# A change to a kernel

A Trainium2 kernel in raw Bass. Each change is traced through the code before it is run; then its result is given, and at the end why.

## The inputs

From the reference program:

~~~python
kernel_name = 'mk_adaln_d1_jaxref_r4_dd7f69'
_drawn_inputs = setup_inputs
def setup_inputs(seed: int=0):
    np.random.seed(seed)
    _w = jnp.asarray
    def _L0_attn_setup():
        import jax, jax.numpy as jnp
        import numpy as np
        BH = 32
        BW = 32
        key = jax.random.key(seed)
        k1, k2, k3, k4 = jax.random.split(key, 4)
        B, S, K, N = (2, 512, 1024, 1024)
        data = jax.random.normal(k1, (B, S, K), dtype=jnp.float32)
        weight = jax.random.normal(k2, (N, K), dtype=jnp.float32) * 0.02
        bias = jax.random.normal(k3, (N,), dtype=jnp.float32) * 0.02
        Nb, Kb = (N // BH, K // BW)
        block_on = jax.random.uniform(k4, (Nb, Kb)) < 0.3
        mask = jnp.repeat(jnp.repeat(block_on, BH, axis=0), BW, axis=1).astype(jnp.int32)
        return {'data': data, 'mask': mask, 'weight': weight, 'bias': bias}
    _L0_attn_in = _L0_attn_setup()
    def _L0_ffn_setup():
        import jax, jax.numpy as jnp
        import numpy as np
        D_MODEL = 1024
        D_FF = 2752
        def _dequant_matmul(x, w_int, s):
            w = w_int.astype(jnp.float32) * s
            return x @ w.T
        key = jax.random.key(seed)
        ks = jax.random.split(key, 7)
        x = jax.random.normal(ks[0], (4, 512, D_MODEL), dtype=jnp.float32)
        gate_w = jax.random.randint(ks[1], (D_FF, D_MODEL), -128, 128, dtype=jnp.int32)
        up_w = jax.random.randint(ks[2], (D_FF, D_MODEL), -128, 128, dtype=jnp.int32)
        down_w = jax.random.randint(ks[3], (D_MODEL, D_FF), -128, 128, dtype=jnp.int32)
        gate_s = jax.random.uniform(ks[4], (D_FF, 1), dtype=jnp.float32) * 0.01
        up_s = jax.random.uniform(ks[5], (D_FF, 1), dtype=jnp.float32) * 0.01
        down_s = jax.random.uniform(ks[6], (D_MODEL, 1), dtype=jnp.float32) * 0.01
        return {'x': x, 'gate_w': gate_w, 'gate_s': gate_s, 'up_w': up_w, 'up_s': up_s, 'down_w': down_w, 'down_s': down_s}
    _L0_ffn_in = _L0_ffn_setup()
    _L0_c = _w((lambda *s: np.random.randn(*s).astype(np.float32) * 0.05)(1, 1024))
    _L0_wmod = _w((lambda *s: np.random.randn(*s).astype(np.float32) * 0.05)(1024, 6 * 1024) * 1024 ** (-0.5))
    _d = {'L0_attn_data': _L0_attn_in['data'], 'L0_attn_mask': _L0_attn_in['mask'], 'L0_attn_weight': _L0_attn_in['weight'], 'L0_attn_bias': _L0_attn_in['bias'], 'L0_ffn_gate_w': _L0_ffn_in['gate_w'], 'L0_ffn_gate_s': _L0_ffn_in['gate_s'], 'L0_ffn_up_w': _L0_ffn_in['up_w'], 'L0_ffn_up_s': _L0_ffn_in['up_s'], 'L0_ffn_down_w': _L0_ffn_in['down_w'], 'L0_ffn_down_s': _L0_ffn_in['down_s'], 'L0_c': _L0_c, 'L0_wmod': _L0_wmod}
    _x0 = _d['L0_attn_data']
    _d['L0_attn_data'] = jax.random.normal(jax.random.fold_in(jax.random.key(seed), 1), (1, 2048, 1024), dtype=_x0.dtype)
    del _x0
    return _d
def setup_inputs(seed=0):
    import zlib
    import numpy as np
    out = dict(_drawn_inputs(seed))
    spreads = {}
    factors = {'L0_attn_bias': 7.937}
    for name, (base, spread) in spreads.items():
        noise = np.random.default_rng([zlib.crc32(name.encode()), seed]).standard_normal(out[name].shape)
        drawn = base * np.exp(spread * noise) if base else spread * noise
        out[name] = jnp.asarray(drawn.astype(out[name].dtype))
    for name, factor in factors.items():
        out[name] = (out[name] * factor).astype(out[name].dtype)
    return out
~~~

## The kernel

This version passes the check below. Parts that the changes do not touch are left out, as marked.

~~~python
from contextlib import ExitStack
import concourse.bass as bass
from concourse import mybir
F32 = mybir.dt.float32
F16 = mybir.dt.float16
I32 = mybir.dt.int32
ALU = mybir.AluOpType
ACT = mybir.ActivationFunctionType
AXX = mybir.AxisListType.X
P = 128
EPS = 1e-5
GATE_FLOOR = 0.25
def adaln_kernel(nc, data, mask, weight, bias, gate_w, gate_s, up_w, up_s, down_w, down_s, c_in, wmod, out):
    T, D = data.shape[1], data.shape[2]
    F = gate_w.shape[0]
    Q = 32
    A = P // Q
    KT = D // P
    KA = D // A
    NT = T // P
    H = 512
    FT = F // P
    FL = F - FT * P
    FA = FT * Q
    assert FL == P // 2 and FT % 2 == 1 and D == 2 * H and KA == KT * Q and NT == 16 and FT == 21
    NB = D // Q
    FC = 3
# ... lines 28 to 34 stand in the diff
    NC = 7
    HE = NC * 2 * H
    B11, B21, T1, B22, T3, T2, T4 = range(NC)
# ... lines 38 to 40 left out
    x1_d = nc.dram_tensor("x1_scratch", (NT, P, D), F32).ap()
# ... lines 42 to 52 left out
    with ExitStack() as ctx:
        ctx.enter_context(nc.allow_non_contiguous_dma(reason="the scales of the weights, once, 22 KB"))
        def sem(name):
            return ctx.enter_context(nc.semaphore(name))
        small = ctx.enter_context(nc.sbuf_tensor("small", [P, SMALL], F32))
        ident = ctx.enter_context(nc.sbuf_tensor("ident", [P, P], F32))[:, :]
        WORK = nc.sbuf_bytes_remaining // 64 * 64
        work = ctx.enter_context(nc.sbuf_tensor("work", [P, WORK // 4], F32))
        def at(o, nbytes, dt=F32):
            assert o % 4 == 0 and nbytes % 4 == 0 and o + nbytes <= WORK, (o, nbytes, WORK)
            v = work[:, o // 4:(o + nbytes) // 4]
            return v if dt == F32 else v.bitcast(dt)
# ... lines 65 to 67 left out
        O_BC0 = 0
        O_WC = O_BC0 + NJ * 2 * HE
# ... lines 70 to 72 left out
        O_X = O_GBS + 4 * D
# ... lines 74 to 90 left out
        xt = [at(o + 4 * D * k, 4 * D) for k in range(2)]
        o += 2 * 4 * D
        O_XG = o
        xg = [at(o + 4 * D * k, 4 * D) for k in range(2)]
        o += 2 * 4 * D
        O_X1 = o
        x1 = [at(o + 4 * D * k, 4 * D) for k in range(2)]
        o += 2 * 4 * D
        O_Z1 = o
        z1, z2 = at(o, 4 * D), at(o + 4 * D, 4 * D)
        o += 2 * 4 * D
        O_HF = o
        hf = [at(o + 4 * D * k, 4 * D) for k in range(2)]
        o += 2 * 4 * D
        tb = at(o, 4 * D)
        o += 4 * D
        O_GA = o
        ga, gab = at(o, 4 * D), at(o + 4 * D, 4 * D)
# ... lines 109 to 128 left out
        QL = 2 * NT - 1
        HQ = H // 2
# ... lines 131 to 134 left out
        PIECE = KT * H
        unit16 = [at(4 * PIECE * k, 4 * PIECE) for k in range(5)]
        late = at(O_X + 4 * KT * D + 2 * 4 * D, 4 * PIECE)
        mid = at(O_Z1 + 4 * D, 4 * PIECE)
        o = 5 * 4 * PIECE
        msum = at(o, 4 * NB * KT)
        o += 4 * NB * KT
# ... lines 142 to 153 stand in the diff
            assert used[0] <= SMALL
            return small[:, used[0] - n:used[0]]
        NF = FT + 1
        cvec = cols(KT)
        csil = cols(KT)
        colm = cols(4 * KT)
        sgs = cols(NF)
# ... lines 161 to 169 stand in the diff
        two = cols(1)
        share = cols(1)
        bmx = cols(4)
        bma = cols(4)
        b1, g1, p1, s1, i1, b2, u2, p2, s2, i2 = (cols(1) for _ in range(10))
        pA = ctx.enter_context(nc.psum_tensor("pA", [P, 4, H], F32))
        pB = ctx.enter_context(nc.psum_tensor("pB", [P, 4, H], F32))
# ... lines 177 to 182 left out
        rowp = [pB[:, 2:4, :].rearrange("p h n -> p (h n)"), pB[:, 2:4, :].rearrange("p h n -> p (h n)")]
# ... lines 184 to 190 left out
        scales_loaded = sem("scales_loaded")
        bias_loaded = sem("bias_loaded")
        down_s_loaded = sem("down_s_loaded")
        piece_loaded = [sem(f"piece_loaded{m}") for m in range(12)]
        row_summed = sem("row_summed")
# ... lines 196 to 203 stand in the diff
        w_loaded = [sem(f"w_loaded{r}") for r in range(KT)]
        mask_summed = sem("mask_summed")
        mask_total = sem("mask_total")
        mask_bits = sem("mask_bits")
        w_masked = [sem(f"w_masked{r}") for r in range(KT)]
        w_turned = sem("w_turned")
        wT_ready = sem("wT_ready")
        cols1_ready = sem("cols1_ready")
# ... lines 212 to 214 left out
        bounds_in = sem("bounds_in")
        bounds_out = sem("bounds_out")
# ... lines 217 to 219 left out
        mv_done = [sem(f"mv_done{k}") for k in range(2)]
        ve_done = [sem(f"ve_done{k}") for k in range(2)]
        rstd_done = [sem(f"rstd_done{k}") for k in range(2)]
        z_done = [sem(f"z_done{k}") for k in range(2)]
# ... lines 224 to 226 left out
        xg_ready = sem("xg_ready")
        attn_done = sem("attn_done")
# ... lines 229 to 234 stand in the diff
        lo_ready = sem("lo_ready")
        stage_stored = sem("stage_stored")
# ... lines 237 to 263 left out
        scaled = sem("scaled")
        res_ready = sem("res_ready")
# ... lines 266 to 273 stand in the diff
        GROUPS += [(c, b) for c in range(SK, FT - SK) for b in range(2)]
        GROUPS += [(c, b) for b in range(2) for c in range(FT - SK, FT)]
        NG = len(GROUPS)
        TAIL_BEFORE = {GROUPS.index((FT - SK, 1)): 0, NG - 1: 1}
        NWC = 4
# ... lines 279 to 302 left out
            return n
        def trn_of(u):
# ... lines 305 to 325 stand in the diff
            eng.tensor_tensor(w, w, bits, ALU.mult).then_inc(w_masked[r], 1)
        def combos_of(t):
# ... lines 328 to 333 left out
        def _(sp):
            def load_x(t):
                sp.dma_start(xt[par(t)], x_v[t]).then_inc(x_loaded[par(t)], 16)
            def load_piece(m):
                if m in (4, 6):
                    sp.wait_ge(row_summed, m // 2 - 1)
                elif m in (5, 7):
# ... lines 341 to 352 stand in the diff
                kind, c, g = UNITS[u]
                s = u % 2
                if u >= 2:
                    sp.wait_ge(unit_turned, u - 1)
                for a in range(A):
                    rows = stg[s][Q * a:Q * (a + 1)]
                    if kind == "gu":
                        sp.dma_start(rows.rearrange("p (b k) -> p b k", b=A), gu_v[g][c, a]).then_inc(unit_loaded[s], 16)
# ... lines 361 to 373 left out
            load_piece(1)
            load_x(1)
            load_piece(2)
            load_piece(3)
            for g in range(2):
                for r in range(4 * g, 4 * g + 4):
# ... lines 380 to 401 stand in the diff
            for u in range(EARLY, EARLY + 2):
                load_unit(u)
            sp.wait_ge(attn_done, NT)
# ... lines 405 to 407 left out
            sp.wait_ge(lo_ready, NT)
            sp.wait_ge(hi_ready, NT)
# ... lines 410 to 427 left out
            load_h2(0)
            sp.wait_ge(p3_done, NG)
# ... lines 430 to 436 stand in the diff
                sp.dma_start(io[g % 4], x1_d[g // 2, :, (g % 2) * H:(g % 2 + 1) * H]).then_inc(x1_loaded[g % 4], 16)
            for g in range(4):
                load_x1(g)
            for g in range(2 * NT):
# ... lines 441 to 463 left out
        def _(pool):
# ... lines 465 to 479 left out
            def link(*ins):
                for i in ins:
                    i.then_inc(pool_step, 1)
                steps[0] += len(ins)
# ... lines 484 to 492 stand in the diff
            rstd_of(0, 0)
# ... lines 494 to 523 stand in the diff
                pool.wait_ge(sums_ready, 4 * n + 1)
                pool.tensor_tensor(b12, b12, b11, ALU.subtract).then_inc(sums_ready, 1)
                pool.wait_ge(sums_ready, 4 * n + 2)
                pool.tensor_tensor(t2, b22, b12, ALU.subtract).then_inc(sums_ready, 1)
                pool.wait_ge(sums_ready, 4 * n + 3)
                pool.wait_ge(hi_ready, r)
                pool.wait_ge(lo_ready, r)
                pool.tensor_tensor(b21, b21, t2, ALU.subtract).then_inc(sums_ready, 1)
            def pair_sums(c):
                w = wc[c % NWC]
                pool.wait_ge(unit_cast, UNITS.index(("gu", c, 1)) + 1)
                pool.tensor_tensor(w[:, S1], w[:, S3], w[:, A22], ALU.add).then_inc(pool_sum, 1)
                pool.wait_ge(pool_sum, 3 * c + 1)
                pool.tensor_tensor(w[:, S2], w[:, S1], w[:, A11], ALU.subtract).then_inc(pool_sum, 1)
                pool.tensor_tensor(w[:, S3], w[:, A11], w[:, S3], ALU.subtract).then_inc(pool_sum, 1)
# ... lines 539 to 567 stand in the diff
                    pool.wait_ge(x1_ready, t + 1)
# ... lines 569 to 577 stand in the diff
                c, b = GROUPS[g]
                pool.wait_ge((hi1_ready, hi2_ready)[half], g + 1)
# ... lines 580 to 613 left out
        def _(act):
# ... lines 615 to 627 stand in the diff
            act.wait_ge(acc_used, 2)
            act.activation(colm[:, 0:KT], colp[:, 0:KT], ACT.Copy).then_inc(cols1_ready, 1)
            act.activation(colm[:, KT:2 * KT], colp[:, KT:2 * KT], ACT.Copy, bias=1.0).then_inc(cols1_ready, 1)
            act.wait_ge(cols1_ready, 2)
            def shift_scale(dst, src, L):
                for c in range(KT):
                    last = act.activation(dst[:, c, :], src[:, c, :], ACT.Identity,
                                          scale=colm[:, (2 * L + 1) * KT + c:(2 * L + 1) * KT + c + 1],
                                          bias=colm[:, 2 * L * KT + c:2 * L * KT + c + 1])
                return last
            z1T_c = z1T.rearrange("p h (c t) -> p (h c) t", t=P)
            z2T_c = z2T.rearrange("p h (c t) -> p (h c) t", t=P)
# ... lines 640 to 650 left out
            for n in range(2 * KT):
                half, r = n % 2, TURNS[n // 2]
# ... lines 653 to 685 stand in the diff
                if kind == "gu":
                    if c == 0 and g == 0:
# ... lines 688 to 694 stand in the diff
                    dst = wc[c % NWC][:, (A11, S3)[g]:(A11, S3)[g] + 2]
                    act.activation(dst.rearrange("p m c f -> p (m c f)"), trn_of(u), ACT.Copy).then_inc(unit_cast, 1)
                elif kind == "tail":
                    act.wait_ge(p3_done, last_group_of(c - NWC) + 1)
                    act.activation(wc[c % NWC][:, 0:2].rearrange("p m c f -> p (m c f)"), trn_of(u), ACT.Copy)\
                       .then_inc(unit_cast, 1)
                else:
                    if dn_index[u]:
                        act.wait_ge(down_stored, 16 * dn_index[u])
                    if kind == "dn":
                        act.activation(dcast[:, 0:CF * P], trn_of(u)[:, 0:CF * P], ACT.Copy).then_inc(unit_cast, 1)
# ... lines 706 to 736 stand in the diff
            def take(dst, src):
                return act.activation(dst, src, ACT.Copy)
            def hi_of(g, half):
# ... lines 740 to 742 left out
                act.activation(h2o[g % 2][half][:, 0], up[half].rearrange("p (j t) -> p j t", j=NJ), ACT.Copy,
                               scale=1.0 / LO).then_inc((hi1_ready, hi2_ready)[half], 1)
            def silu_of(g, half):
                c, _ = GROUPS[g]
# ... lines 747 to 749 left out
            def tail_of(blk, half):
# ... lines 751 to 756 left out
                ps = tail_bank[half]
# ... lines 758 to 811 left out
        def _(pe):
            def transpose(L, t):
                z, dst, taken = ((z1, z1T, hT1_ready), (z2, z2T, hf_ready))[L]
                zc = z.rearrange("p (c k) -> p c k", c=KT)
                pe.wait_ge(z_done[L], t + 1)
                if t >= 1:
                    pe.wait_ge(taken, t)
                for c in range(KT):
                    last = pe.transpose(dst[:, c // 4, (c % 4) * P:(c % 4 + 1) * P], zc[:, c], ident)
                last.then_inc(t_done[L], 1)
            def attend(t, h, ks=range(KT)):
                if h == 0:
                    pe.wait_ge(hT1_ready, t + 1)
                    if t in (2, 3):
                        pe.wait_ge(evacuated, t - 1)
                    elif t >= 4:
                        pe.wait_ge(pair_free, t - 3)
                for c in ks:
                    last = pe.matmul(pA[:, 2 * par(t) + h, :], hT1[par(t)][:, c, :], wT[:, c, h * H:(h + 1) * H],
                                     start=(c == 0), stop=(c == KT - 1))
                if h == 1 and c == KT - 1:
                    last.then_inc(attn_done, 1)
# ... lines 834 to 844 left out
            def gate_row(v, dst):
                for h in range(2):
                    wait_summed(pe, 2 * v + h)
                for h in range(2):
                    last = pe.matmul(dst[:, h * H:(h + 1) * H], two.to_broadcast([P, P]), acc[v][:, h * H:(h + 1) * H],
                                     start=True, stop=True)
                last.then_inc(acc_used, 1)
# ... lines 852 to 857 left out
            def row_sum(v):
                pe.wait_ge(piece_loaded[2 * v], 16)
                w = mp[2 * v].rearrange("p (t n) -> p t n", t=KT)
                for t in range(KT):
                    last = pe.matmul(rowsum[v], csil[:, t:t + 1].to_broadcast([P, P]), w[:, t],
                                     start=(t == 0), stop=(t == KT - 1))
                last.then_inc(row_summed, 1)
            def turn_rows(n):
                r = TURNS[n]
                pe.wait_ge(w_masked[r], 1)
                for half in range(2):
                    if n:
                        pe.wait_ge(wT_ready, 2 * n + half - 1)
                    for c in range(4):
                        d = 4 * half + c
                        last = pe.transpose(turned[half][:, P * c:P * (c + 1)], wst[r][:, P * d:P * (d + 1)], ident)
                    last.then_inc(w_turned, 1)
# ... lines 875 to 883 left out
            for n in range(4):
# ... lines 885 to 901 stand in the diff
                if t <= LAST - 1:
# ... lines 903 to 913 stand in the diff
                    attend(t, 1)
                if t == 4:
# ... lines 916 to 923 stand in the diff
                    for c in range(KT // 2):
                        for s in range(2):
                            begin = first and i == 0 and c == 0 and s == 0
                            last = pe.matmul(ps, w[:, m, c], bc[b][:, mv_, s, c], start=begin,
                                             stop=(i == n - 1 and c == KT // 2 - 1 and s == 1), skip_group_check=True)
                last.then_inc(done, 1)
# ... lines 930 to 1021 left out
        def _(dve):
            steps = [0]
            def link(*ins):
                for i in ins:
                    i.then_inc(dve_step, 1)
                steps[0] += len(ins)
                dve.wait_ge(dve_step, steps[0])
            def stats(L, t, src):
# ... lines 1030 to 1045 stand in the diff
            def norm1(t):
                stats1(t)
# ... lines 1048 to 1062 stand in the diff
                dve.wait_ge(evacuated, t + 1)
                link(dve.tensor_tensor(x1[t], x1[t], ga, ALU.mult))
                finish(t)
            def turn_unit(u):
# ... lines 1067 to 1070 left out
                if kind in ("gu", "tail"):
                    if u == EARLY + 1:
                        dve.wait_ge(t_done[0], NT)
                    dve.transpose(trn_of(u).rearrange("p (c b i) -> p c b i", c=KT, b=A),
                                  s.rearrange("p (b c i) -> p c b i", b=A, c=KT)).then_inc(unit_turned, 1)
                elif kind == "dn":
                    n = A * CF * Q
                    dve.transpose(trn_of(u)[:, 0:n].rearrange("p (c b i) -> p c b i", c=CF, b=A),
                                  s[:, 0:n].rearrange("p (b c i) -> p c b i", b=A, c=CF)).then_inc(unit_turned, 1)
                else:
# ... lines 1081 to 1096 stand in the diff
                link(dve.tensor_scalar(dst.bitcast(I32), src.bitcast(I32), 0x7FFFFFFF, None, ALU.bitwise_and))
                link(dve.scalar_tensor_tensor(out=dst, in0=dst, scalar=2 * GATE_FLOOR, in1=tmp_row,
                                              op0=ALU.max, op1=ALU.mult))
            def sum_half(v, h):
                m = 2 * v + h
                dve.wait_ge(piece_loaded[m], 16)
                if v == 2:
                    dve.wait_ge(acc_used, 1)
                if v == 3:
                    dve.wait_ge(w_turned, KT)
# ... lines 1107 to 1120 stand in the diff
                    dve.tensor_reduce(msum[:, NB * r:NB * (r + 1)], mst[r].rearrange("p (b i) -> p b i", i=Q), AXX, ALU.add)\
                       .then_inc(mask_summed, 1)
                dve.wait_ge(mask_total, g + 1)
                dve.tensor_scalar(msum[:, 4 * NB * g:4 * NB * (g + 1)], sump[g], 0.0, None, ALU.is_gt)\
                   .then_inc(mask_bits, 1)
                dve.wait_ge(mask_bits, g + 1)
# ... lines 1127 to 1130 left out
            norm1(0)
            dve.wait_ge(silu_c_done, 1)
            sum_half(0, 1)
# ... lines 1134 to 1145 stand in the diff
                dve.wait_ge(ga_ready, 1)
            s_b, one_cb = colm[:, 2 * KT:3 * KT], colm[:, 3 * KT:4 * KT]
            def bound_of(k, v):
                m = mag[:, 0:v.shape[1]]
                link(dve.scalar_tensor_tensor(out=m, in0=v, scalar=-1.0, in1=v, op0=ALU.mult, op1=ALU.max))
                dve.tensor_reduce(bmx[:, k:k + 1], m, AXX, ALU.max).then_inc(bounds_in, 1)
                dve.wait_ge(bounds_in, (k + 2) % 4 + 1)
# ... lines 1153 to 1159 left out
            def scales():
# ... lines 1161 to 1176 left out
                dve.tensor_scalar(one_cb, one_cb, s1, None, ALU.mult).then_inc(cols2_ready, 1)
                dve.tensor_scalar(s_b, s_b, s1, None, ALU.mult).then_inc(cols2_ready, 1)
            def gate_b():
                dve.wait_ge(acc_used, 6)
                clamp_gate(gbs, gb_sign, rowp[1])
# ... lines 1182 to 1228 stand in the diff
            def hi_plus(dst, ps, snap):
                return dve.tensor_tensor(dst, ps, snap, ALU.add)
            def times(g, half):
                c, _ = GROUPS[g]
# ... lines 1233 to 1243 left out
            def tail_of(blk, half):
                n = 2 * blk + half
                lo_h, up_h = slice(0, FL), slice(FL, P)
                ps = tail_bank[half]
# ... lines 1248 to 1343 left out
~~~

## The check

Each version is built for the chip and then run in the instruction-level simulator with its race detector on. The run must end, and the outputs must be finite and agree with the reference within bounds. A version can fail by a data race, a semaphore race, a deadlock, NaN or inf, wrong values, a read of memory that it has not written, or a refusal by the build. The simulator fills memory that was never written with NaN and refuses most reads of bytes that still belong to an earlier tile. The race detector takes semaphore waits and drains, with what follows from them, as order. Queue order serves between TensorE's matmuls and transposes, except in the row-tile case below; on another engine it does not order a compute instruction's write after an earlier compute instruction's read, whatever the distance. It also counts as data races, when nothing orders them, two engines on one PSUM bank and 32-partition quadrant, reads included; two matmuls from different row tiles of one tiling mode into one bank and quadrant; and two Pool instructions in which different Q7 cores both read or both write the same 16 partitions, the cores being counted from each operand's start partition. A wait on an engine's compute instruction covers its earlier compute instructions. Most reads of SBUF or PSUM bytes last written under another tensor's name are refused, padding included.

## Change 1, to the kernel above

~~~diff
--- before.py
+++ after.py
@@ -28,7 +28,7 @@
     CF = FT // FC
     LO = 2048.0
     W_MAX = 128.0
-    SMALL = 208
+    SMALL = 224
     LAST = NT - 1
     NBLK = 2
     NJ = 4
@@ -142,12 +142,17 @@
         assert o + 2 * 4 * D <= O_GBS and O_X + 4 * KT * D + 2 * 4 * D + 4 * PIECE == O_R2
         mst = [b_[:, D * k:D * (k + 1)].bitcast(I32) for b_ in (late, unit16[4]) for k in range(4)]
         wst = [mid[:, D * k:D * (k + 1)] for k in range(4)] + [ga, gab] + [at(o + 4 * D * k, 4 * D) for k in range(2)]
-        mp = [unit16[k] for k in (0, 1, 2, 3, 0, 1, 2, 3, 4, 0)] + [at(O_WC, 4 * PIECE)] * 2
+        mp = [unit16[k] for k in (0, 1, 2, 3, 0, 1, 2, 3, 4, 0, 1)] + [at(O_WC, 4 * PIECE)]
         o = O_GA + 2 * 4 * D
         acc_a = at(o, 4 * D)
         blk1 = at(o + 4 * D, 4 * P)
         assert 4 * D <= 2 * D + 4 * H and 4 * P <= 2 * H
         acc = [acc_a, gbs, acc_a, hf[0], acc_a, gbs]
+        x1_late = [late[:, D * k:D * (k + 1)] for k in range(4)]
+        o = O_BC0 + 3 * 2 * HE
+        hf_late = [at(o + 4 * D * k, 4 * D) for k in range(2)]
+        tb_late = at(o + 2 * 4 * D, 4 * D)
+        assert 3 * 4 * D <= 2 * HE
         used = [0]
         def cols(n):
             used[0] += n
@@ -161,9 +166,9 @@
         sus = cols(NF)
         mag = cols(NF)
         bnst = [cols(12) for _ in range(2)]
-        mv = [[cols(2)] * 2, [cols(2), cols(2)]]
+        mv = [[cols(2)] * 6, [cols(2) for _ in range(6)]]
         ve = [cols(1) for _ in range(2)]
-        rstd = [[cols(1)] * 2, [cols(1), cols(1)]]
+        rstd = [[cols(1)] * 6, [cols(1) for _ in range(6)]]
         mhalf = cols(1)
         eps = cols(1)
         one = cols(1)
@@ -196,8 +201,6 @@
         row_copied = sem("row_copied")
         evacuated = sem("evacuated")
         dve_summed = sem("dve_summed")
-        pool_summed = sem("pool_summed")
-        piece_scaled = sem("piece_scaled")
         acc_used = sem("acc_used")
         cols2_copied = sem("cols2_copied")
         m_loaded = [sem(f"m_loaded{r}") for r in range(KT)]
@@ -229,6 +232,7 @@
         pair_free = sem("pair_free")
         x1_ready = sem("x1_ready")
         x1_stored = [sem(f"x1_stored{k}") for k in range(2)]
+        x1_late_stored = sem("x1_late_stored")
         hf_ready = sem("hf_ready")
         sums_ready = sem("sums_ready")
         hi_ready = sem("hi_ready")
@@ -266,8 +270,7 @@
         x1_loaded = [sem(f"x1_loaded{k}") for k in range(4)]
         res_stored = [sem(f"res_stored{k}") for k in range(4)]
         last_stored = sem("last_stored")
-        DVE_SUMMED = {1: 1, 3: 2, 4: 3, 5: 4, 6: 6, 8: 8, 10: 9, 11: 10}
-        POOL_SUMMED = {7: 2, 9: 4}
+        SUMMED = [1, 3, 4, 5, 6, 7, 8, 9, 10, 11]
         TURNS = [0, 2, 1, 3, 4, 6, 5, 7]
         SK = 3
         GROUPS = [(c, b) for b in range(2) for c in range(SK)]
@@ -305,21 +308,24 @@
             return trn_b if u >= EARLY and u % 2 else trn_a
         dn_index = {u: n for n, u in enumerate(w for w in range(NUNIT) if UNITS[w][0] in ("dn", "dnl"))}
         TAIL_UNIT = [k[0] for k in UNITS].index("tail")
+        MID = {3: 0, 6: 1, 7: 3, 8: 5, 9: 6, **{t: t - 2 for t in range(10, NT + 1)}}
+        END = {6: 2, 7: 4, 9: 7}
+        SUMS_AT = {6: 1, 7: 3, 8: 5, 10: 7, **{t: t - 2 for t in range(11, LAST + 1, 2)}}
         NCONST = 13
         block = ctx.enter_context(nc.Block())
         def par(t):
             return t % 2
-        def halves_of(v, h, src):
-            if v in (0, 1, 2, 5):
-                return [(acc[v][:, h * H:(h + 1) * H], src)]
-            by_tile = acc[v].rearrange("p (c a i) -> p a c i", c=KT, a=A)
-            return [(by_tile[:, 2 * h + k], src[:, k * KA:(k + 1) * KA].rearrange("p (c i) -> p c i", c=KT))
-                    for k in range(A // 2)]
+        def place(t):
+            return t if t < 6 else t % 2
+        def x1_of(t):
+            return x1_late[t - 2] if 2 <= t < 6 else x1[t % 2]
+        def hf_of(r):
+            return hf_late if r in (2, 3) else hf
+        def tb_of(r):
+            return tb_late if r in (2, 3) else tb
         def wait_summed(eng, m):
-            if m in DVE_SUMMED:
-                eng.wait_ge(dve_summed, DVE_SUMMED[m])
-            else:
-                eng.wait_ge(pool_summed, POOL_SUMMED[m])
+            n = SUMMED.index(m) + 1
+            eng.wait_ge(dve_summed, n + sum(1 for k in SUMMED[:n] if 6 <= k < 10))
         def mask_rows(eng, r):
             w = wst[r].rearrange("p (b i) -> p b i", i=Q)
             bits = msum[:, NB * r:NB * (r + 1)].rearrange("p (b o) -> p b o", o=1).to_broadcast([P, NB, Q])
@@ -341,12 +347,10 @@
                     wait_summed(sp, m - 4)
                 elif m == 8:
                     sp.wait_ge(mask_summed, KT)
-                elif m == 9:
-                    wait_summed(sp, 4)
-                elif m == 10:
-                    sp.wait_ge(acc_used, 5)
+                elif m in (9, 10):
+                    wait_summed(sp, m - 5)
                 elif m == 11:
-                    wait_summed(sp, 10)
+                    wait_summed(sp, 8)
                 dst = mp[m].rearrange("p (t n) -> p t n", t=KT)
                 sp.dma_start(dst, mod_v[:, :, m * H:(m + 1) * H]).then_inc(piece_loaded[m], 16)
             def load_unit(u):
@@ -380,22 +384,32 @@
                     sp.dma_start(mst[r], m_v[r]).then_inc(m_loaded[r], 16)
                 for r in TURNS[4 * g:4 * g + 4]:
                     sp.dma_start(wst[r], w_v[r]).then_inc(w_loaded[r], 16)
+                if g == 0:
+                    load_piece(4)
+                    load_piece(5)
             for i in range(2):
                 sp.wait_ge(x_copied, i + 1)
                 sp.wait_ge(z_done[0], i + 1)
                 load_x(i + 2)
-            load_piece(4)
-            load_piece(5)
-            for m in range(6, 10):
-                load_piece(m)
+            load_piece(6)
+            load_piece(7)
+            sp.wait_ge(w_turned, 2 * KT)
+            sp.dma_start(gab, bias.rearrange("(o n) -> o n", o=1).to_broadcast([P, D])).then_inc(bias_loaded, 16)
+            load_piece(8)
+            load_piece(9)
+            for s_in, s_col, r in ((gate_s, sgs, 0), (up_s, sus, P // 2)):
+                for a in range(A):
+                    src = s_in[FA * a:FA * (a + 1), :].rearrange("(c i) o -> i (c o)", i=Q)
+                    sp.dma_start(s_col[Q * a:Q * (a + 1), 0:FT], src).then_inc(scales_loaded, 16)
+                sp.dma_start(s_col[r:r + FL, FT:NF], s_in[FT * P:F, :]).then_inc(scales_loaded, 16)
             for t in range(1, NT + 1):
                 if t <= LAST - 3:
                     sp.wait_ge(z_done[0], t + 2)
                     sp.wait_ge(xg_ready, t + 2)
                     load_x(t + 3)
+                if t == 2:
+                    load_piece(10)
                 if t == 5:
-                    load_piece(10)
-                if t == 7:
                     load_piece(11)
                 if 8 <= t < 8 + EARLY:
                     load_unit(t - 8)
@@ -430,7 +444,8 @@
             load_h2(1)
             load_h2(2)
             for k in range(2):
-                sp.wait_ge(x1_stored[k], 16 * NT // 2)
+                sp.wait_ge(x1_stored[k], 16 * (NT - 4) // 2)
+            sp.wait_ge(x1_late_stored, 16 * 4)
             def load_x1(g):
                 if g >= 4:
                     sp.wait_ge(res_stored[g % 4], 16 * (g // 4))
@@ -484,9 +499,9 @@
                 pool.wait_ge(pool_step, steps[0])
             def rstd_of(L, n):
                 pool.wait_ge(mv_done[L], n + 1)
-                pool.tensor_tensor(ve[L], mv[L][par(n)][:, 1:2], eps, ALU.add).then_inc(ve_done[L], 1)
+                pool.tensor_tensor(ve[L], mv[L][place(n)][:, 1:2], eps, ALU.add).then_inc(ve_done[L], 1)
                 pool.wait_ge(ve_done[L], n + 1)
-                pool.tensor_tensor(rstd[L][par(n)], ve[L], mhalf, ALU.pow).then_inc(rstd_done[L], 1)
+                pool.tensor_tensor(rstd[L][place(n)], ve[L], mhalf, ALU.pow).then_inc(rstd_done[L], 1)
             def add_bias(t):
                 pool.wait_ge(x_loaded[par(t)], 16 * (t // 2) + 16)
                 pool.tensor_tensor(xg[par(t)], xt[par(t)], gab, ALU.add).then_inc(xg_ready, 1)
@@ -494,30 +509,18 @@
             pool.tensor_copy(xg[0], xt[0]).then_inc(x_copied, 1)
             rstd_of(0, 1)
             pool.tensor_copy(xg[1], xt[1]).then_inc(x_copied, 1)
-            def sum_right(v):
-                pool.wait_ge(piece_scaled, v - 2)
-                if v == 3:
-                    pool.wait_ge(w_turned, KT)
-                if v == 4:
-                    pool.wait_ge(acc_used, 3)
-                w = mp[2 * v + 1].rearrange("p (t n) -> p t n", t=KT)
-                n = KT // 2
-                while n > 1:
-                    link(pool.tensor_tensor(w[:, 0:n], w[:, 0:n], w[:, n:2 * n], ALU.add))
-                    n //= 2
-                for (dst, a), (_, b) in zip(halves_of(v, 1, w[:, 0]), halves_of(v, 1, w[:, 1])):
-                    pool.tensor_tensor(dst, a, b, ALU.add).then_inc(pool_summed, 1)
             for n in range(2, KT, 4):
                 pool.wait_ge(mask_bits, n // 4 + 1)
                 pool.wait_ge(w_loaded[TURNS[n]], 16)
                 mask_rows(pool, TURNS[n])
             def sums(r):
                 n = r // 2
-                b11, b21 = hf[0][:, 0:H], hf[0][:, H:2 * H]
-                b12, b22 = hf[1][:, 0:H], hf[1][:, H:2 * H]
-                t3, t2 = tb[:, 0:H], tb[:, H:2 * H]
+                hf0, hf1 = hf_of(r)
+                b11, b21 = hf0[:, 0:H], hf0[:, H:2 * H]
+                b12, b22 = hf1[:, 0:H], hf1[:, H:2 * H]
+                t3, t2 = tb_of(r)[:, 0:H], tb_of(r)[:, H:2 * H]
                 pool.wait_ge(hf_ready, r + 1)
-                if r > 1:
+                if r > 3:
                     pool.wait_ge(lo_ready, r - 1)
                     pool.wait_ge(hi_ready, r - 1)
                 pool.tensor_tensor(t3, b22, b12, ALU.subtract).then_inc(sums_ready, 1)
@@ -539,29 +542,23 @@
                 pool.wait_ge(pool_sum, 3 * c + 3)
                 pool.tensor_tensor(w[:, S4], w[:, A12], w[:, S2], ALU.subtract).then_inc(pair_ready, 1)
             rstd_of(0, 2)
-            rstd_of(0, 3)
             for t in range(NT + 1):
+                if t == 5:
+                    pool.wait_ge(bounds_in, 4)
+                    pool.partition_all_reduce(bma, bmx, P, bass.bass_isa.ReduceOp.max).then_inc(bounds_out, 1)
                 if 3 <= t <= LAST - 2:
                     rstd_of(0, t + 2)
                 if t in (12, 14):
                     pool.wait_ge(lo_ready, t - 2)
                     pool.wait_ge(hi_ready, t - 2)
                     pool.dma_start(bc_d[(t - 12) // 2], stage.rearrange("p m s e -> p (m s e)")).then_inc(stage_stored, 16)
-                if t == 3:
-                    sum_right(3)
-                    sum_right(4)
-                if t == 4:
-                    pool.wait_ge(bounds_in, 4)
-                    pool.partition_all_reduce(bma, bmx, P, bass.bass_isa.ReduceOp.max).then_inc(bounds_out, 1)
                 if t == 0:
                     pool.wait_ge(ga_ready, 1)
                     pool.wait_ge(x_copied, 2)
                     for i in range(2):
                         pool.tensor_tensor(xg[i], xg[i], gab, ALU.add).then_inc(xg_ready, 1)
-                if t in (5, 6):
-                    sums(2 * t - 9)
-                elif t >= 7 and t % 2 == 1:
-                    sums(t - 2)
+                if t in SUMS_AT:
+                    sums(SUMS_AT[t])
                 if t <= LAST:
                     rstd_of(1, t)
                 if t <= LAST:
@@ -569,9 +566,9 @@
                 if t <= LAST - 2:
                     add_bias(t + 2)
                 if t <= LAST:
-                    pool.dma_start(x1_d[t], x1[par(t)]).then_inc(x1_stored[par(t)], 16)
-                if t == 1:
-                    rstd_of(0, 4)
+                    pool.dma_start(x1_d[t], x1_of(t)).then_inc(x1_late_stored if 2 <= t < 6 else x1_stored[par(t)], 16)
+                if t in (0, 1):
+                    rstd_of(0, t + 3)
                 if t in (12, 14, 15):
                     pair_sums((12, 14, 15).index(t))
             def store_h2(g, half):
@@ -615,13 +612,6 @@
             act.wait_ge(consts_set, NCONST)
             act.wait_ge(c_loaded, 16)
             act.activation(csil, cvec, ACT.Silu).then_inc(silu_c_done, 1)
-            def scale_right(v):
-                m = 2 * v + 1
-                act.wait_ge(piece_loaded[m], 16)
-                w = mp[m].rearrange("p (t n) -> p t n", t=KT)
-                for t in range(KT):
-                    last = act.activation(w[:, t], w[:, t], ACT.Copy, scale=csil[:, t:t + 1])
-                last.then_inc(piece_scaled, 1)
             for v in range(2):
                 act.wait_ge(row_summed, v + 1)
                 act.activation(acc[v][:, 0:H], rowsum[v], ACT.Copy).then_inc(row_copied, 1)
@@ -653,33 +643,34 @@
                 act.wait_ge(w_turned, n + 1)
                 act.activation(wT[:, 4 * half:4 * half + 4, P * r:P * (r + 1)],
                                turned[half].rearrange("p (c n) -> p c n", n=P), ACT.Copy).then_inc(wT_ready, 1)
-            def load_scales():
-                act.dma_start(gab, bias.rearrange("(o n) -> o n", o=1).to_broadcast([P, D])).then_inc(bias_loaded, 16)
-                for s_in, s_col, r in ((gate_s, sgs, 0), (up_s, sus, P // 2)):
-                    for a in range(A):
-                        src = s_in[FA * a:FA * (a + 1), :].rearrange("(c i) o -> i (c o)", i=Q)
-                        act.dma_start(s_col[Q * a:Q * (a + 1), 0:FT], src).then_inc(scales_loaded, 16)
-                    act.dma_start(s_col[r:r + FL, FT:NF], s_in[FT * P:F, :]).then_inc(scales_loaded, 16)
             def second_input(r):
                 act.wait_ge(t_done[1], r + 1)
-                if r >= 2:
+                if r in (4, 5):
+                    act.wait_ge(lo_ready, 2)
+                elif r >= 6:
                     act.wait_ge(lo_ready, r if r % 2 == 0 else r - 1)
-                shift_scale(hf[par(r)].rearrange("p (c t) -> p c t", c=KT), z2T_c, 1).then_inc(hf_ready, 1)
+                shift_scale(hf_of(r)[par(r)].rearrange("p (c t) -> p c t", c=KT), z2T_c, 1).then_inc(hf_ready, 1)
             def hi_part(r):
                 dst = combos_of(r)
+                hf0, hf1 = hf_of(r)
+                if r == 2:
+                    wait_summed(act, 10)
+                if r == 8:
+                    act.wait_ge(z_done[1], 6)
+                    act.wait_ge(x1_late_stored, 16 * 4)
                 if r % 2 == 0:
                     act.wait_ge(hf_ready, r + 1)
                     if r in (10, 12):
                         act.wait_ge(stage_stored, 16 * (r - 8) // 2)
                     if r == 14:
                         act.wait_ge(attn_done, NT)
-                    act.activation(dst[:, B11:B21 + 1, 0], hf[0].rearrange("p (m e) -> p m e", m=2), ACT.Copy)\
+                    act.activation(dst[:, B11:B21 + 1, 0], hf0.rearrange("p (m e) -> p m e", m=2), ACT.Copy)\
                        .then_inc(hi_ready, 1)
                 else:
                     act.wait_ge(sums_ready, 4 * (r // 2) + 4)
-                    act.activation(dst[:, T1:B22 + 1, 0], hf[1].rearrange("p (m e) -> p m e", m=2), ACT.Copy)
-                    act.activation(dst[:, T3:T2 + 1, 0], tb.rearrange("p (m e) -> p m e", m=2), ACT.Copy)
-                    act.activation(dst[:, T4, 0], hf[0][:, H:2 * H], ACT.Copy).then_inc(hi_ready, 1)
+                    act.activation(dst[:, T1:B22 + 1, 0], hf1.rearrange("p (m e) -> p m e", m=2), ACT.Copy)
+                    act.activation(dst[:, T3:T2 + 1, 0], tb_of(r).rearrange("p (m e) -> p m e", m=2), ACT.Copy)
+                    act.activation(dst[:, T4, 0], hf0[:, H:2 * H], ACT.Copy).then_inc(hi_ready, 1)
             def cast_unit(u):
                 kind, c, g = UNITS[u]
                 act.wait_ge(unit_turned, u + 1)
@@ -688,7 +679,7 @@
                         wait_summed(act, 11)
                     if c == NWC - 1 and g == 0:
                         for k in range(2):
-                            act.wait_ge(x1_stored[k], 16 * NT // 2)
+                            act.wait_ge(x1_stored[k], 16 * (NT - 4) // 2)
                         act.wait_ge(z_done[1], NT)
                     if c >= NWC and g == 0:
                         act.wait_ge(p3_done, last_group_of(c - NWC) + 1)
@@ -706,31 +697,36 @@
                     else:
                         act.activation(dcast[0:FL, :], trn_of(u)[0:FL, :], ACT.Copy)
                         act.activation(dcast[FL:P, :], trn_of(u)[FL:P, :], ACT.Copy, scale=1.0 / LO).then_inc(unit_cast, 1)
-            load_scales()
             evacuate(0)
             turn_out(2)
             evacuate(1)
             for t in range(2, NT + 1):
-                if 7 <= t <= LAST and t != 13:
+                if 11 <= t <= LAST and t != 13:
                     hi_part(t - 3)
                 if t <= LAST - 1:
                     turn_out(t + 1)
                 if t == 13:
                     hi_part(t - 3)
-                if t == 2:
-                    scale_right(3)
-                    scale_right(4)
-                if t == 4:
+                if t == 5:
                     act.wait_ge(cols2_ready, 2)
-                    wait_summed(act, 9)
                     second_input(0)
-                if t in (5, 6):
-                    r = 2 * (t - 5)
+                    hi_part(0)
+                if t in (6, 7):
+                    r = 2 * t - 11
+                    second_input(r)
+                    second_input(r + 1)
                     hi_part(r)
-                    second_input(r + 1)
                     hi_part(r + 1)
-                    second_input(r + 2)
-                if 7 <= t <= LAST:
+                if t == 8:
+                    second_input(5)
+                    hi_part(5)
+                if t == 9:
+                    second_input(6)
+                    hi_part(6)
+                    second_input(7)
+                if t == 10:
+                    hi_part(7)
+                if 10 <= t <= LAST:
                     second_input(t - 2)
                 if 9 <= t < 9 + EARLY:
                     cast_unit(t - 9)
@@ -885,17 +881,18 @@
                 turn_rows(n)
             pe.wait_ge(wT_ready, KT)
             attend(0, 0)
+            attend(1, 0, range(0, 4))
             mask_total_of(1)
-            attend(1, 0, range(0, 4))
-            turn_rows(4)
             attend(1, 0, range(4, KT))
-            for n in range(5, KT):
+            pe.wait_ge(mask_bits, 2)
+            pe.wait_ge(cols1_ready, 2)
+            gate_row(2, rowp[0])
+            for n in range(4, KT):
                 turn_rows(n)
             pe.wait_ge(wT_ready, 2 * KT)
             attend(0, 1)
             transpose(0, 2)
             attend(1, 1)
-            gate_row(2, rowp[0])
             for t in range(2, NT + 1):
                 if t <= LAST:
                     attend(t, 0)
@@ -903,11 +900,8 @@
                     transpose(0, t + 1)
                 if t == 3:
                     pe.wait_ge(ga_ready, 1)
-                    transpose(1, 0)
-                if t in (5, 6):
-                    transpose(1, 2 * t - 9)
-                elif t >= 7:
-                    transpose(1, t - 2)
+                if t in MID:
+                    transpose(1, MID[t])
                 if t == 5:
                     pe.wait_ge(cols2_copied, 1)
                 if t <= LAST:
@@ -916,8 +910,8 @@
                     pe.wait_ge(pair_free, 2)
                     for v in (3, 4):
                         columns(v, colp2[:, KT * (v - 3):KT * (v - 2)])
-                if t in (5, 6):
-                    transpose(1, 2 * t - 8)
+                if t in END:
+                    transpose(1, END[t])
             def product(ps, b, w, terms, first, done):
                 n = len(terms)
                 for i, (m, mv_) in enumerate(terms):
@@ -1030,16 +1024,16 @@
                 for h in range(2):
                     dve.bn_stats(bnst[L][:, 6 * h:6 * h + 6], src[:, h * H:(h + 1) * H])
                 dve.drain()
-                dve.bn_aggr(mv[L][par(t)], bnst[L]).then_inc(mv_done[L], 1)
+                dve.bn_aggr(mv[L][place(t)], bnst[L]).then_inc(mv_done[L], 1)
             def normalise(L, t):
-                z, src = ((z1, xt[par(t)]), (z2, x1[par(t)]))[L]
+                z, src = ((z1, xt[par(t)]), (z2, x1_of(t)))[L]
                 dve.wait_ge(rstd_done[L], t + 1)
                 if t >= 1:
                     dve.wait_ge(t_done[L], t)
                 if L:
                     z = z.rearrange("p (c a i) -> p a c i", c=KT, a=A)
                     src = src.rearrange("p (a c i) -> p a c i", c=KT, a=A)
-                dve.tensor_scalar(z, src, mv[L][par(t)][:, 0:1], rstd[L][par(t)], ALU.subtract, ALU.mult).then_inc(z_done[L], 1)
+                dve.tensor_scalar(z, src, mv[L][place(t)][:, 0:1], rstd[L][place(t)], ALU.subtract, ALU.mult).then_inc(z_done[L], 1)
             def stats1(t):
                 dve.wait_ge(x_loaded[par(t)], 16 * (t // 2) + 16)
                 stats(0, t, xt[par(t)])
@@ -1048,15 +1042,17 @@
                 normalise(0, t)
             def finish(t):
                 dve.wait_ge(xg_ready, t + 1)
-                dve.tensor_tensor(x1[par(t)], x1[par(t)], xg[par(t)], ALU.add).then_inc(x1_ready, 1)
+                dve.tensor_tensor(x1_of(t), x1_of(t), xg[par(t)], ALU.add).then_inc(x1_ready, 1)
                 dve.wait_ge(x1_ready, t + 1)
-                stats(1, t, x1[par(t)])
+                stats(1, t, x1_of(t))
             def residual(t):
                 dve.wait_ge(attn_done, t + 1)
-                dve.wait_ge(x1_stored[par(t)], 16 * (t // 2))
-                dve.wait_ge(z_done[1], t - 1)
+                if t >= 6:
+                    before = t - 6 if t < 8 else t - 2
+                    dve.wait_ge(x1_stored[par(t)], 16 * (t // 2 - 2))
+                    dve.wait_ge(z_done[1], before + 1)
                 ps = pA[:, 2 * par(t):2 * par(t) + 2, :].rearrange("p h n -> p (h n)")
-                dve.tensor_tensor(x1[par(t)], ps, ga, ALU.mult).then_inc(pair_free, 1)
+                dve.tensor_tensor(x1_of(t), ps, ga, ALU.mult).then_inc(pair_free, 1)
                 dve.wait_ge(pair_free, t - 1)
                 finish(t)
             def residual_of_evacuated(t):
@@ -1081,16 +1077,17 @@
                     dve.transpose(trn_of(u), s).then_inc(unit_turned, 1)
             def lo_part(r):
                 dst = combos_of(r)
+                hf0, hf1 = hf_of(r)
                 dve.wait_ge(hi_ready, r + 1)
                 if r % 2 == 0:
-                    dve.tensor_tensor(dst[:, B11:B21 + 1, 1], hf[0].rearrange("p (m e) -> p m e", m=2),
+                    dve.tensor_tensor(dst[:, B11:B21 + 1, 1], hf0.rearrange("p (m e) -> p m e", m=2),
                                       dst[:, B11:B21 + 1, 0], ALU.subtract).then_inc(lo_ready, 1)
                 else:
-                    dve.tensor_tensor(dst[:, T1:B22 + 1, 1], hf[1].rearrange("p (m e) -> p m e", m=2),
+                    dve.tensor_tensor(dst[:, T1:B22 + 1, 1], hf1.rearrange("p (m e) -> p m e", m=2),
                                       dst[:, T1:B22 + 1, 0], ALU.subtract)
-                    dve.tensor_tensor(dst[:, T3:T2 + 1, 1], tb.rearrange("p (m e) -> p m e", m=2),
+                    dve.tensor_tensor(dst[:, T3:T2 + 1, 1], tb_of(r).rearrange("p (m e) -> p m e", m=2),
                                       dst[:, T3:T2 + 1, 0], ALU.subtract)
-                    dve.tensor_tensor(dst[:, T4, 1], hf[0][:, H:2 * H], dst[:, T4, 0], ALU.subtract)\
+                    dve.tensor_tensor(dst[:, T4, 1], hf0[:, H:2 * H], dst[:, T4, 0], ALU.subtract)\
                        .then_inc(lo_ready, 1)
             def clamp_gate(dst, tmp_row, src):
                 link(dve.tensor_scalar(tmp_row, src, 0.0, -0.5, ALU.is_ge, ALU.add))
@@ -1107,14 +1104,20 @@
                 if v == 4:
                     dve.wait_ge(acc_used, 3)
                 w = mp[m].rearrange("p (t n) -> p t n", t=KT)
-                link(*[dve.tensor_scalar(dst, src, csil[:, 0:1], None, ALU.mult) for dst, src in halves_of(v, h, w[:, 0])])
-                for t in range(1, KT):
-                    sums = [dve.scalar_tensor_tensor(out=dst, in0=src, scalar=csil[:, t:t + 1], in1=dst,
-                                                     op0=ALU.mult, op1=ALU.add) for dst, src in halves_of(v, h, w[:, t])]
-                    if t < KT - 1:
-                        link(*sums)
-                for i in sums:
-                    i.then_inc(dve_summed, 1)
+                moved = v in (3, 4)
+                dst = w[:, 0] if moved else acc[v][:, h * H:(h + 1) * H]
+                link(dve.tensor_scalar(dst, w[:, 0], csil[:, 0:1], None, ALU.mult))
+                for t in range(1, KT - 1):
+                    link(dve.scalar_tensor_tensor(out=dst, in0=w[:, t], scalar=csil[:, t:t + 1], in1=dst,
+                                                  op0=ALU.mult, op1=ALU.add))
+                parts = [(dst, w[:, KT - 1], dst)]
+                if moved:
+                    by_tile = acc[v].rearrange("p (c a i) -> p a c i", c=KT, a=A)
+                    parts = [(by_tile[:, 2 * h + k],) + tuple(s[:, k * KA:(k + 1) * KA].rearrange("p (c i) -> p c i", c=KT)
+                                                              for s in (w[:, KT - 1], dst)) for k in range(2)]
+                for out_, last_row, so_far in parts:
+                    dve.scalar_tensor_tensor(out=out_, in0=last_row, scalar=csil[:, KT - 1:KT], in1=so_far,
+                                             op0=ALU.mult, op1=ALU.add).then_inc(dve_summed, 1)
             def mask_rows_of(g):
                 for r in range(4 * g, 4 * g + 4):
                     dve.wait_ge(m_loaded[r], 16)
@@ -1134,12 +1137,13 @@
             norm1(1)
             sum_half(1, 1)
             mask_rows_of(0)
+            for h in range(2):
+                sum_half(2, h)
             mask_rows_of(1)
             norm1(2)
-            for h in range(2):
-                sum_half(2, h)
             def gate_a():
                 dve.wait_ge(acc_used, 3)
+                dve.wait_ge(w_turned, 2 * KT)
                 clamp_gate(ga, tb, rowp[0])
                 dve.wait_ge(bias_loaded, 16)
                 dve.tensor_tensor(gab, gab, ga, ALU.mult).then_inc(ga_ready, 1)
@@ -1182,47 +1186,49 @@
                 dve.wait_ge(down_s_loaded, 16)
                 dve.scalar_tensor_tensor(out=gbs, in0=gbs, scalar=i2, in1=down_s_row,
                                          op0=ALU.mult, op1=ALU.mult).then_inc(gb_ready, 1)
-            norm1(3)
             gate_a()
+            sum_half(3, 0)
             residual_of_evacuated(0)
             normalise(1, 0)
+            norm1(3)
             residual_of_evacuated(1)
             norm1(4)
             dve.wait_ge(scales_loaded, 16 * 2 * (A + 1))
             bound_of(2, sgs)
             bound_of(3, sus)
+            sum_half(3, 1)
             residual(2)
             norm1(5)
-            sum_half(3, 0)
             normalise(1, 1)
             sum_half(4, 0)
             residual(3)
-            stats1(6)
+            sum_half(4, 1)
+            norm1(6)
+            residual(4)
             cols2()
-            normalise(0, 6)
+            norm1(7)
             scales()
-            for t in range(4, NT + 1):
-                if 5 <= t <= LAST - 2:
+            residual(5)
+            sum_half(5, 0)
+            for t in range(6, NT + 1):
+                if t <= LAST - 2:
                     norm1(t + 2)
-                if t == 5:
-                    lo_part(0)
-                    lo_part(1)
-                if t == 6:
-                    lo_part(2)
-                if 7 <= t <= LAST:
+                if t in (6, 7, 8):
+                    lo_part(2 * t - 12)
+                if t == 10:
+                    lo_part(6)
+                    lo_part(7)
+                if 11 <= t <= LAST:
                     lo_part(t - 3)
-                if t < 7:
-                    normalise(1, t - 2)
-                elif t <= LAST:
-                    normalise(1, t - 1)
+                if t in MID and t > 3 and t <= LAST:
+                    normalise(1, MID[t] + 1)
                 if t <= LAST:
                     residual(t)
-                if t == 6:
-                    lo_part(3)
-                    normalise(1, 5)
-                if t == 7:
-                    sum_half(5, 0)
-                if t == 8:
+                if t in END:
+                    normalise(1, END[t] + 1)
+                if t in (6, 7, 8):
+                    lo_part(2 * t - 11)
+                if t == 9:
                     sum_half(5, 1)
                 if 9 <= t < 9 + EARLY:
                     turn_unit(t - 9)
~~~

### Trace

1. Hunks in order.
- `SMALL` goes from 208 to 224.
- `mp[10]` moves to `unit16[1]`. `x1_late` overlays `late`; `hf_late` and `tb_late` overlay the fourth bc slot.
- `mv` and `rstd` get six places for L=1. `pool_summed` and `piece_scaled` go, and `x1_late_stored` comes.
- `SUMMED`, `MID`, `END`, `SUMS_AT` and the place helpers are new.
- SP loads pieces 4 to 11, the bias and the scales at new points.
- Pool drops `sum_right`, and its sums follow `SUMS_AT`.
- ACT drops `scale_right` and `load_scales`, and its second inputs and hi parts are rescheduled.
- PE moves `gate_row(2)` ahead of the last four `turn_rows` and transposes by `MID` and `END`.
- DVE does all remaining halves and reorders the early tiles.

2. Columns. `mv` needs 2+12 instead of 2+4, and `rstd` 1+6 instead of 1+2, so growth is 12 against 16 added. `WORK` falls by 64 bytes; the other offsets cannot be totalled from the printed lines.

3. Does `wait_summed` count right? DVE runs halves 1, 3, 4, 5, 6, 7, 8, 9, 10, 11, the order of `SUMMED`. Halves 6 to 9 end in two instructions, each incrementing. For m=8, n=7 plus 3 gives 10, which is 4 + 3·2. For m=11, 10+4=14. All match, on one engine.

4. Piece buffers. `PIECE` takes 16384 bytes. Pieces 9 and 10 reuse the buffers of 4 and 5 and wait for halves 4 and 5. Piece 11 sits at 57344..73728, across `unit16[3]` (piece 7) and `unit16[4]` (piece 8); `wait_summed(sp, 8)` covers 7 and 8, since half 7 is earlier. Piece 8 waits `mask_summed` KT for `mst[4..7]`. These close.

5. Late buffers. `hf_late`/`tb_late` take 43008..55296, under pieces 6 and 7. The first write is `second_input(2)`, which waits `t_done[1]` 3, hence `z_done[1]` 3, from `normalise(1, 2)` at DVE t=6, behind `sum_half(4, 1)`. A wait on an engine's compute instruction covers its earlier compute instructions. If combos of tiles 6 and 7 use that slot, the first is `hi_part(6)`, after `hf_ready` 7. That second input waited `lo_ready` 6, so `lo_part(3)` and `hi_part(3)` are past.

6. Combos over pieces. `hi_part(0)` follows `cols2_ready`, raised in `scales()` after half 9, so piece 9 in bytes 0..16384 is finished. Piece 10 at 16384..32768 is guarded by `if r == 2: wait_summed(act, 10)`. Closed.

7. `x1_late`. Tiles 2 to 5 overwrite `mst[0..3]`, last read by reductions whose chain DVE awaited through `mask_bits`. Whatever `hi_part(8)` overlays is guarded by `z_done[1]` 6 and `x1_late_stored` 64, a full count of four DMAs. The Trainium skill says only the full count means a DMA has landed; these waits use full counts.

8. `x1` reuse. At t=6, `before`=0: `z_done[1]` 1 and `x1_stored[0]` 16. At t=8, `before`=6: `z_done[1]` 7 and 32, tiles 0 and 6. At t=9 it needs 8, and `normalise(1, 7)` comes from `MID[9]`=6 before the residual. At t=15, 16·5 is tiles 1, 7, 9, 11, 13. The final 16·12/2=96 is six tiles per parity. The same z wait protects `mv[1]` and `rstd[1]` places 0 and 1.

9. `ve[1]` is single: can Pool's add of tile t+1 pass the pow of tile t? After t=0 and t=1, `rstd_of(0, 3)` and `rstd_of(0, 4)` wait on Pool's own `ve_done[0]`; from t=3 to 13, `rstd_of(0, t+2)` does so. For t=14 and 15, DVE normalises t-1 before `residual(t)`, so `rstd_done` was awaited. Ordered.

10. Sequence coverage. Normalise L=1: 0 and 1 early, then 2, 3 at t=6, 4, 5 at 7, 6 at 8, 7, 8 at 9, 9 at 10, up to 14 at 15. PE transposes 0 at t=3, then 1, 2; 3, 4; 5; 6, 7; 8, and so on. Hi parts run 0 | 1, 2 | 3, 4 | 5 | 6 | 7 | 8, lo parts 0, 1 | 2, 3 | 4, 5 | none | 6, 7 | 8. Sums run 1, 3, 5, 7, 9. Nothing is skipped; tile 15 falls in left-out lines, as before.

11. Deadlock at the start? SP waits `w_turned` 16 before the bias. PE's last turns need `gate_row(2)`, hence halves 4 and 5, whose pieces SP loaded earlier in group 0, plus `mask_bits` 2. DVE reaches both before `gate_a`; `norm1(2)` needs tile 2, loaded before the bias. `norm1(3)` needs `rstd_of(0, 3)`, issued by Pool at t=0 after `x1_ready` 1, which DVE has already made. No cycle.

12. Around t=4 and 5. PE's columns at t=4 need halves up to 9, all before `residual(4)`; `attend(4, 1)` precedes the columns. `cols2()` gives `bounds_in` 4; Pool waits for it at t=5, ahead of `rstd_of(0, 7)`, and DVE calls `cols2()` before `norm1(7)`. `residual(5)` needs `attend(5, 1)`, behind `cols2_copied`. It advances.

13. Middle trips. At t=6, `sums(1)` needs `hf_ready` 2 and `lo_ready` 1, and `lo_part(0)` precedes `normalise(1, 2)`. `hi_part(1)` then gets `sums_ready` 4, and `lo_part(1)` comes last on DVE. At t=7, `second_input(4)` waits `lo_ready` 2, already given. At t=10, `sums(7)` needs `lo_ready` 7, from `lo_part(6)` ahead of `lo_part(7)`. No wait points backward.

14. Does skipping the wait in `sums(3)` race on `t3`? It writes `tb_late`, unlike `sums(1)`. `sums(5)` returns to `tb` with `lo_ready` 4 and `hi_ready` 4, past `lo_part(1)`.

15. PSUM for the early `gate_row(2)`. It writes `pB[:, 2:4]`; new waits on `mask_bits` 2 and `cols1_ready` 2 cover earlier readers. `gate_a` reads after `acc_used` 3 and `w_turned` 16. The bank of `turned` is in left-out lines, so whether the last turns touch those banks is undecided; no printed line shows it. `transpose(1, 0)` waits `ga_ready`.

16. The moved halves. `dst = w[:, 0]` accumulates with `link` each time, and the last step writes permuted views of `acc[v]` with matching [P, KT, Q] shapes on DVE. `acc[4]` waits `acc_used` 3. `gab` and `ga` are rewritten only after `w_turned` 16, as the wst slots they share.

17. No printed line yields a failure. The riskiest new access is `hf_late` over pieces 6 and 7, closed by `act.wait_ge(t_done[1], r + 1)`. Residual doubt is the hidden PSUM map and the layout behind `late`. The forecast is a pass.

Verdict before the run: it passes the check (chance of passing: 73 in 100).

### Result

The version passed the check. It also gave the right result on a Trainium2 chip.

## Why change 1 passed

A near version failed with a semaphore race:

~~~text
SemaphoreRace: DVE (I-8404) waits for semaphore $179 x1_stored0 >= 16, which can be met by Pool (I-728) (incremented it to 16) and also by Pool (I-776) (incremented it to 48): on hardware the wait may pass after either.
~~~

From that version to this one:

~~~diff
--- before.py
+++ after.py
@@ -233,4 +233,5 @@
         x1_ready = sem("x1_ready")
         x1_stored = [sem(f"x1_stored{k}") for k in range(2)]
+        x1_late_stored = sem("x1_late_stored")
         hf_ready = sem("hf_ready")
         sums_ready = sem("sums_ready")
@@ -444,5 +445,6 @@
             load_h2(2)
             for k in range(2):
-                sp.wait_ge(x1_stored[k], 16 * NT // 2)
+                sp.wait_ge(x1_stored[k], 16 * (NT - 4) // 2)
+            sp.wait_ge(x1_late_stored, 16 * 4)
             def load_x1(g):
                 if g >= 4:
@@ -565,5 +567,5 @@
                     add_bias(t + 2)
                 if t <= LAST:
-                    pool.dma_start(x1_d[t], x1_of(t)).then_inc(x1_stored[par(t)], 16)
+                    pool.dma_start(x1_d[t], x1_of(t)).then_inc(x1_late_stored if 2 <= t < 6 else x1_stored[par(t)], 16)
                 if t in (0, 1):
                     rstd_of(0, t + 3)
@@ -656,6 +658,5 @@
                 if r == 8:
                     act.wait_ge(z_done[1], 6)
-                    for k in range(2):
-                        act.wait_ge(x1_stored[k], 16 * 3)
+                    act.wait_ge(x1_late_stored, 16 * 4)
                 if r % 2 == 0:
                     act.wait_ge(hf_ready, r + 1)
@@ -679,5 +680,5 @@
                     if c == NWC - 1 and g == 0:
                         for k in range(2):
-                            act.wait_ge(x1_stored[k], 16 * NT // 2)
+                            act.wait_ge(x1_stored[k], 16 * (NT - 4) // 2)
                         act.wait_ge(z_done[1], NT)
                     if c >= NWC and g == 0:
@@ -1049,5 +1050,5 @@
                 if t >= 6:
                     before = t - 6 if t < 8 else t - 2
-                    dve.wait_ge(x1_stored[par(t)], 16 * (before // 2 + 1))
+                    dve.wait_ge(x1_stored[par(t)], 16 * (t // 2 - 2))
                     dve.wait_ge(z_done[1], before + 1)
                 ps = pA[:, 2 * par(t):2 * par(t) + 2, :].rearrange("p h n -> p (h n)")
~~~

The place where it could most easily have broken is reusing `x1[0]` and `x1[1]` at tiles 6 and 7, because tiles 2 to 5 now go to `x1_late` and their stores need not be awaited first.

In the near version all stores raised `x1_stored[par(t)]`. `residual(6)` has `before` 0 and waited `16 * (before // 2 + 1)`, which is 16. The stores of tiles 0, 2 and 4 could by then have raised the semaphore to 48. The message reports this: `x1_stored0 >= 16`, met by I-728 (to 16) and by I-776 (to 48), likely the stores of tiles 0 and 4.

The deciding rule comes from the message, and the Trainium skill's DMA page supports it: when DMAs in flight share a semaphore, increments of a later one can fill the count of an earlier one.

Here `x1_late_stored if 2 <= t < 6 else x1_stored[par(t)]` takes those four stores off. `16 * (t // 2 - 2)` gives 16 at tiles 6 and 7 and 32 at 8. Tile 6's store waits `x1_ready` 7, which follows `residual(6)`'s wait, so only tile 0 can meet 16. `x1_late_stored` is awaited only at `16 * 4`, all four stores. The old kernel waited `16 * (t // 2)` in every `residual(t)`, from tile 2 on, keeping one store per semaphore in flight.

The trace in hindsight. Step 8 decided it: it recounted 16, 32 and 80 correctly and named the tiles, but did not ask whether another store could be in flight on the same semaphore. Step 7 gave the full-count rule without the shared-semaphore hazard. Step 17 named `hf_late` as riskiest, whereas the near run failed at `x1_stored`.

Step 10 is incomplete: printed hi and lo parts stop at tile 12, so 13 and 14, not tile 15 alone, lie in left-out lines.

Steps 12 (`cols2()` body) and 15 (PSUM map) rested on left-out lines, and step 5's combos slot was an "if". The pass settles these for the checker, and the chip gave the right result.

To carry over. When a change adds buffers so that several stores may be outstanding, check for each wait on a shared DMA semaphore at an intermediate count whether a later store that is not ordered after the stores the wait counts can already be raising it.
